# A change to a kernel

A Trainium2 kernel in raw Bass. Each change is traced through the code before it is run; then its result is given, and at the end why.

## The inputs

From the reference program:

~~~python
kernel_name = 'mk_decoder_postln_d1_seqx_r2_33f22c'
~~~

The reference program's inputs, by name, type and shape:

~~~text
x: float32 [8, 100, 512]
ctx_1024: float32 [8, 722, 512]
L0_attn_key: float32 [1024, 4, 512]
L0_attn_value: float32 [1024, 4, 512]
L0_attn_u_w: float32 [1024, 512]
L0_attn_u_b: float32 [1024]
L0_attn_v_w: float32 [1024, 512]
L0_attn_v_b: float32 [1024]
L0_attn_o_w: float32 [512, 1024]
L0_attn_o_b: float32 [512]
L0_attn_pos: float32 [8, 1023]
L0_attn_zero: float32 [8, 1]
L0_attn_neg: float32 [8, 1023]
L0_xattn_Wq: float32 [512, 512]
L0_xattn_bq: float32 [512]
L0_xattn_Wk: float32 [512, 512]
L0_xattn_bk: float32 [512]
L0_xattn_Wv: float32 [512, 512]
L0_xattn_bv: float32 [512]
L0_xattn_Wo: float32 [512, 512]
L0_xattn_bo: float32 [512]
L0_ffn_W1: float32 [8, 2048, 512]
L0_ffn_W2: float32 [8, 512, 2048]
L0_ffn_Wr: float32 [8, 512]
~~~

## The kernel

This version passes the check below. Parts that the changes do not touch are left out, as marked.

~~~python
from collections import namedtuple
import numpy as np
import concourse.bass as bass
from concourse import mybir
F32 = mybir.dt.float32
F32R = mybir.dt.float32r
I32 = mybir.dt.int32
ALU = mybir.AluOpType
ACT = mybir.ActivationFunctionType
AX = mybir.AxisListType.X
P = 128
N, L, D = 8, 100, 512
T = N * L
HT = T // 2
KD = D // P
TILES = -(-T // P)
# ... lines 17 to 24 left out
E, DFF = 8, 2048
CAPS = (240, 240, 240, 240, 240, 184, 152, 128)
CMAX = CAPS[0]
CT = -(-CMAX // P)
CE = CAPS[1]
LATE = (2, 5, 3, 7, 4, 6)
FINAL = len(LATE) - 1
CF = CAPS[LATE[FINAL]]
MAX_OVER = 7
POS1 = MAX_OVER + 1
# ... lines 35 to 40 stand in the diff
HF = CF // 2
AHEAD = 3
NPICK = 9
RING = 4
# ... lines 45 to 47 left out
WO_FROM = 3
WARM = 5
WARM_LAST = 5
WARM_RANK = 9
# ... lines 52 to 60 stand in the diff
FIRST = 12
ORDER = [(1, 0), (1, 1), (2, 0), (1, 2), (2, 1), (1, 3), (2, 2), (2, 3)]
PER = len(ORDER)
EXTRA = 2
FIRST_LOOP = FIRST + PER - 1
TURN = [(1, 0), (2, 3), (1, 1), (2, 0), (1, 2), (2, 1), (1, 3), (2, 2)]
LATE_PIECES = len(LATE) * PER + 1
assert FIRST % RING == 0 and PER % RING == 0
Late = namedtuple("Late", "n")
def rows(t):
    return min(P, T - t * P)
# ... lines 72 to 78 stand in the diff
            offset = top[0]
            top[0] += -(-int(np.prod(shape[1:])) * 4 // 32) * 32
        return nc.alloc_sbuf_tensor_at(name, list(shape), dt, offset=offset)
    FEAT = KD * T * 4
# ... lines 83 to 109 left out
    moe_top = [region_a]
    def sb_moe(name, shape, dt=F32):
        o = moe_top[0]
        moe_top[0] += int(np.prod(shape[1:])) * 4
        assert moe_top[0] <= region_c
        return sb(name, shape, dt, o)
    xg = sb_moe("xg", [P, CT, D])
    xg_cat = sb_moe("xg_cat", [P, KD, 2, CMAX], F32R)
# ... lines 118 to 123 stand in the diff
    final_lo = sb("final_lo", [P, 2, D], F32R, region_a)
    pick_buf = [sb_moe(f"pick{i}", [P, D]) for i in range(4)]
    x2_hi = sb("x2_hi", [P, TILES, D], F32R, region_a + FEAT)
    x2_lo = sb("x2_lo", [P, TILES, D], F32R, region_a + FEAT + TILES * D * 4)
    slot0 = sb("slot0", [P, TILES, CMAX], F32R, region_a + FEAT + 2 * TILES * D * 4)
    assert region_a + FEAT + (2 * D + CMAX) * TILES * 4 <= region_c
# ... lines 130 to 136 left out
    ident = sb("ident", [P, P])
# ... lines 138 to 140 left out
    before = sb("before", [P, P])
# ... lines 142 to 144 left out
    zeros = sb("zeros", [P, D])
# ... lines 146 to 173 left out
    slots = sb("slots", [P, CMAX])
    n_over_blocks = sb("n_over_blocks", [P, 1], I32)
    row1 = sb("row1", [P, TILES], I32)
    row2 = sb("row2", [P, TILES], I32)
    gate1 = sb("gate1", [P, TILES])
    gate2 = sb("gate2", [P, TILES])
    gate_f = sb("gate_f", [P, TILES])
# ... lines 181 to 186 stand in the diff
        o = router_top[0]
        router_top[0] += -(-int(np.prod(shape[1:])) * 4 // 32) * 32
        assert router_top[0] <= region_c + 2 * FEAT
        return sb(name, shape, dt, o)
    S3 = [P, TILES, E]
    logits = sb_router("logits", S3)
    lg_exp = sb_router("lg_exp", S3)
# ... lines 194 to 217 left out
    n_over = sb_router("n_over", [P, E])
    over_sum = sb_router("over_sum", [P, E, E])
    over_end = sb_router("over_end", [P, E])
    jump = sb_router("jump", [P, E])
    past = sb_router("past", [P, POS1, E])
    of_over = sb_router("of_over", [P, POS1])
    at1 = sb_router("at1", [P, TILES])
# ... lines 225 to 230 stand in the diff
    holders = sb("holders", [P, TILES, CF], F32, holders_at)
    bank = nc.alloc_psum_tensor("bank", [P, 8, 512], F32)
    def sem(name):
        return nc.alloc_semaphore(name)
# ... lines 235 to 269 left out
    g1_mm, cross_out, h_sum = early_late("g1_mm"), early_late("cross_out"), early_late("h_sum")
    h_act, h_split_hi, h_split = early_late("h_act"), early_late("h_split_hi"), early_late("h_split")
    g2_mm, y_read, y_out = early_late("g2_mm"), early_late("y_read"), early_late("y_out")
    filled, loop_turned, early_out = sem("filled"), sem("loop_turned"), sem("early_out")
# ... lines 274 to 280 stand in the diff
    out_ready = sem("out_ready")
    out_ready_pool = sem("out_ready_pool")
    dve_step = sem("dve_step")
    V_ORDER = [0, 4, 5, 6, 1, 2, 3]
    X_PARTS = [(slice(0, 2), slice(0, HT)), (slice(2, KD), slice(0, HT)), (slice(0, KD), slice(HT, T))]
# ... lines 286 to 300 left out
    def after(g):
        return Late(g.n + 1) if isinstance(g, Late) else g + 1
    def cap(g):
        return CAPS[LATE[g.n]] if isinstance(g, Late) else CE
    def parts(c):
        n = -(-c // P)
        return [(s, s * c // n, c // n) for s in range(n)]
    def signal(pair, g, shift=0):
        return pair[1] if isinstance(g, Late) and g.n >= shift else pair[0]
# ... lines 310 to 314 left out
    def piece_slot(g, j):
        return (FIRST + ORDER.index(TURN[j])) % RING if is_first(g) else (FIRST_LOOP + j) % RING
# ... lines 317 to 323 left out
    def piece_loaded(g, j):
        slot = piece_slot(g, j)
# ... lines 326 to 337 left out
    def rows_out(n):
        return 16 * sum(len(parts(CAPS[LATE[m - 1]] if m else CE)) for m in range(n + 1))
# ... lines 340 to 342 left out
    with nc.Block() as block:
        @block.sync
        def _(sp):
            def load_piece(i):
                if i >= RING:
                    sp.wait_ge(w_lo, i - RING + 1)
                src = pieces[i] if i < FIRST else ffn_pieces[i - FIRST]
                sp.dma_start(raw[i % RING][:], src).then_inc(w_in[i % RING], 16)
            def load_x(c):
                ks, cols = X_PARTS[c]
                sp.dma_start(x_f[:, ks, cols], x_feat[:, ks, cols]).then_inc(xt_in[c], 16)
            load_x(0)
            sp.dma_start(raw[0][:, 0:1024], pieces[V0][:, 0:1024]).then_inc(v0_in, 16)
            load_x(1)
            sp.dma_start(raw[0][:, 1024:2048], pieces[V0][:, 1024:2048]).then_inc(w_in[0], 16)
            load_x(2)
            sp.dma_start(x[:, 0:FULL, :], x_tok[0:FULL * P].rearrange("(t p) d -> p t d", p=P)).then_inc(x_in, 16)
            sp.dma_start(x[0:LAST, FULL, :], x_tok[FULL * P:T]).then_inc(x_in, 16)
            load_piece(U0)
            sp.dma_start(v_bias[:], v_b.partition_broadcast(P)).then_inc(small_in, 16)
            sp.dma_start(ub_col[:], u_b).then_inc(small_in, 16)
            sp.dma_start(taps[:], mix_taps).then_inc(small_in, 16)
            sp.dma_start(bq_col[:], bq).then_inc(small_in, 16)
            sp.dma_start(bk_col[:], bk).then_inc(small_in, 16)
            sp.dma_start(wr[:], router_w).then_inc(small_in, 16)
            load_piece(U1)
            load_piece(V1)
            sp.dma_start(o_bias[:], o_b.partition_broadcast(P)).then_inc(o_bias_in, 16)
            load_piece(O0)
            sp.wait_ge(zero_set, 1)
            for r0 in range(0, ROWS, P):
                sp.dma_start(routed[r0:r0 + P], zeros[:]).then_inc(zeroed, 16)
# ... lines 375 to 377 left out
            sp.wait_ge(v_biased, 2 * TILES)
            sp.dma_start(att_bias[:], bv_bo.partition_broadcast(P)).then_inc(bias2_in, 16)
            for i in range(CTX1, FIRST):
                load_piece(i)
            def load_first(q):
                i = FIRST + q
                sp.wait_ge(w_lo, i - RING + 1)
                sp.dma_start(raw[i % RING][:], ffn_pieces[q]).then_inc(w_in[i % RING], 16)
            def source(j, mine, behind):
                which, q = TURN[j]
                expert = behind if (which, q) == (2, 3) else mine
                at = ORDER.index((which, q))
                if expert is None:
                    return ffn_pieces[at]
                return ffn_pieces[bass.ds(expert * PER + at, 1)].rearrange("a p n -> (a p) n")
            def load_ahead(g, j, from_):
                slot = piece_slot(g, j)
                sp.wait_ge(*piece_count(w_lo, w_lo_late, g, j - RING, blocks))
                sp.dma_start(raw[slot][:], from_).then_inc((w_in_late if isinstance(g, Late) else w_in)[slot], 16)
            def expert_at(pos):
                at = of_block[0:1, pos:pos + 1] if isinstance(pos, int) else of_block[0:1, bass.ds(pos, 1)]
# ... lines 399 to 405 stand in the diff
                load_first(q)
            sp.wait_ge(blocks_ready, 1)
            blocks = sp.value_load(n_over_blocks[0:1, 0:1], min_val=0, max_val=MAX_OVER) + 2
# ... lines 409 to 411 left out
            with sp.Fori(1, blocks) as g:
# ... lines 413 to 428 left out
            for t in range(TILES):
                if t in ON_POOL:
                    sp.wait_ge(out_ready_pool, ON_POOL.index(t) + 1)
                else:
                    sp.wait_ge(out_ready, t + 1 - sum(u < t for u in ON_POOL))
                sp.dma_start(out[t * P:t * P + rows(t)], x[0:rows(t), t, :]).then_inc(out_done, 16)
            sp.wait_ge(out_done, 16 * TILES)
        @block.gpsimd
        def _(pool):
            pool.memset(ident[:], 0.0).then_inc(consts, 1)
# ... lines 439 to 461 left out
            pool.memset(zeros[:], 0.0).then_inc(zero_set, 1)
# ... lines 463 to 465 left out
            for s in range(E):
                pool.memset(sizes[:, 0, :, s:s + 1], float(CAPS[s])).then_inc(consts, 1)
                pool.memset(sizes[:, 1, :, s:s + 1], float(OFF[s])).then_inc(consts, 1)
            pool.wait_ge(o_bias_in, 16)
            pool.tensor_scalar(o_bias[:], o_bias[:], 0.5, None, ALU.mult).then_inc(half_bias, 1)
# ... lines 471 to 473 left out
            for t in range(TILES):
                a = x[0:rows(t), t, :]
                pool.tensor_tensor(a, a, o_bias[0:rows(t)], ALU.add).then_inc(res1, 1)
            pool.wait_ge(bias2_in, 16)
            pool.wait_ge(x1t_mm, TILES)
            for r, ts in ((P, slice(0, FULL)), (LAST, slice(FULL, TILES))):
                a = x[0:r, ts, :]
                pool.tensor_tensor(a, a, bc(att_bias[0:r, 1:2, :], a.shape), ALU.add).then_inc(res2, 1)
            for n in range(N):
                for r in range(2):
                    pool.wait_ge(s_max, 2 * n + r + 1)
                    s = heads8(probs, n, r)
                    pool.tensor_tensor(s, s, bc(row_max[:, n % 2, 8 * r:8 * r + 8].unsqueeze(2), [L, 8, L]),
                                       ALU.subtract).then_inc(s_sub, 1)
# ... lines 488 to 499 left out
            for t in range(TILES):
                for to in (row1, row2):
                    pool.indirect_dma_start(
                        out=routed, out_offset=bass.IndirectOffsetOnAxis(ap=to[0:rows(t), t:t + 1], axis=0),
                        in_=x[0:rows(t), t, :], in_offset=None).then_inc(scattered, 16)
            pool.wait_ge(scattered, 32 * TILES)
            def gather(g):
# ... lines 507 to 510 left out
                for s, r0, r in parts(cap(g)):
                    at = LATE_ROW[g.n] if isinstance(g, Late) else position(g, blocks) * CE
                    pool.dma_start(xg[0:r, s, :], routed[bass.ds(at + r0, r)]).then_inc(signal(xg_in, g, 1), 16)
# ... lines 514 to 516 left out
            with pool.Fori(1, blocks) as g:
                gather(g + 1)
            for n in range(1, len(LATE)):
                gather(Late(n))
# ... lines 521 to 535 stand in the diff
                pool.tensor_scalar(a, a, less_mean[0:rows(t), t:t + 1], rstd3[0:rows(t), t:t + 1], ALU.add, ALU.mult)\
                    .then_inc(out_ready_pool, 1)
        @block.scalar
        def _(act):
            def split_hi(i):
# ... lines 541 to 543 left out
                act.activation(whi[i % RING][:], raw[i % RING][:], ACT.Copy).then_inc(w_hi, 1)
            def x_hi(c):
                ks, cols = X_PARTS[c]
                act.wait_ge(xt_in[c], 16)
                act.activation(xf_hi[:, ks, cols], x_f[:, ks, cols], ACT.Copy).then_inc(xf_hi_done, 1)
# ... lines 549 to 562 left out
            act.activation(whi[0][:, 0:1024], raw[0][:, 0:1024], ACT.Copy).then_inc(v0_hi, 1)
            x_hi(1)
            act.wait_ge(w_in[0], 16)
            act.activation(whi[0][:, 1024:2048], raw[0][:, 1024:2048], ACT.Copy).then_inc(w_hi, 1)
# ... lines 567 to 611 left out
            def kq(i):
# ... lines 613 to 615 left out
                to, frm = k_feat[:, j, hf * HT:(hf + 1) * HT], bank[:, 6 + i % 2, 0:HT]
                if c:
                    to = q_feat[:, j, :].rearrange("p (n l) -> p n l", n=N)[:, :, hf * L // 2:(hf + 1) * L // 2]
# ... lines 619 to 621 left out
            for i in range(8):
                kq(i)
                if i < TILES:
                    r = rows(i)
                    act.wait_ge(x1t_mm, i + 1)
                    act.activation(x1_hi[:, :, i * P:i * P + r],
                                   bank[:, 4 + i % 2, :].rearrange("p (k c) -> p k c", k=KD)[:, :, 0:r],
                                   ACT.Copy).then_inc(x1t_hi, 1)
# ... lines 630 to 638 left out
            def turned(n, r):
# ... lines 640 to 643 left out
                act.activation(probs_t[:, n % 2, r, :].rearrange("s (j c) -> s j c", j=2),
                               bank[0:L, b:b + 2, 0:G4 * L], ACT.Copy).then_inc(pt_done, 1)
# ... lines 646 to 672 left out
            def x2_out_of_psum(t):
                r = rows(t)
                act.wait_ge(x2t_mm, t + 1)
                act.activation(x2_feat[:, :, t * P:t * P + r],
                               bank[:, 4 + t % 2, :].rearrange("p (k c) -> p k c", k=KD)[:, :, 0:r],
                               ACT.Copy).then_inc(x2t_done, 1)
# ... lines 679 to 683 left out
            def x2_high(t):
                act.activation(x2_hi[0:rows(t), t, :], x[0:rows(t), t, :], ACT.Copy).then_inc(x2_hi_done, 1)
# ... lines 686 to 703 left out
            def xg_halves(g):
                for b in range(2):
                    act.wait_ge(*counted(xgt_mm, g, 2, b + 1, blocks, 1))
                    act.activation(xg_cat[:, 2 * b:2 * b + 2, 0, 0:cap(g)],
                                   bank[:, 6 + b, 0:2 * cap(g)].rearrange("p (k c) -> p k c", k=2), ACT.Copy)\
                       .then_inc(signal(xgt_hi, g, 1), 1)
            def cross_half(g, q, b):
                p, c = 2 * q + b, cap(g)
                act.wait_ge(*counted(g1_mm, g, 8, p + 1, blocks))
                if p >= 2 or not is_first(g):
                    act.wait_ge(*counted(h_sum, g, 8, p - 1, blocks))
                act.activation(cross[:, b, :, 0:c], bank[:, 2 * b:2 * b + 2, c:2 * c], ACT.Copy)\
                   .then_inc(signal(cross_out, g), 1)
            def hidden_silu(g, q, b):
                act.wait_ge(*counted(h_sum, g, 8, 2 * q + b + 1, blocks))
                a = hidden[:, q % 2, 2 * b:2 * b + 2, 0:cap(g)]
                act.activation(a, a, ACT.Silu).then_inc(signal(h_act, g), 1)
            def results_behind(g):
                late = isinstance(g, Late)
                n = len(parts(CAPS[LATE[g.n - 1]] if late and g.n else CE))
                read, stored = y_read[late], y_out[late]
                if late and g.n:
                    act.wait_ge(stored, rows_out(g.n - 1))
                else:
                    act.wait_ge(y_out[0], (blocks if late else g) * 32 - 16)
                act.wait_ge(*counted(g2_mm, g, 4, 0, blocks))
                act.activation(y_sb[:, 0:n, :], bank[:, 4:4 + n, :], ACT.Copy).then_inc(read, 1)
                act.wait_ge(read, g.n + 1 if late else g)
                if late:
# ... lines 733 to 740 stand in the diff
                act.activation(whi[i % RING][:], raw[i % RING][:], ACT.Copy).then_inc(w_hi, 1)
            def hi_ahead(g, j):
                if is_first(g):
                    stream_hi(FIRST + ORDER.index(TURN[j]) + AHEAD)
                    return
                slot = piece_slot(g, j + AHEAD)
                act.wait_ge(*piece_loaded(g, j + AHEAD))
                act.wait_ge(*step_behind(g, j, blocks))
                act.activation(whi[slot][:], raw[slot][:], ACT.Copy)\
                   .then_inc(w_hi_late if isinstance(g, Late) else w_hi, 1)
            def units(g, q, turn=False):
                cross_half(g, q, 0)
                hidden_silu(g, q, 0)
                cross_half(g, q, 1)
                if turn:
                    xg_halves(after(g))
                hidden_silu(g, q, 1)
            def short_units(g, q, turn=False):
# ... lines 759 to 766 left out
                act.wait_ge(*counted(g2_mm, g, 4, q - 1, blocks))
                act.activation(h_hi[:, q % 2, :, 0:c], hidden[:, q % 2, :, 0:c], ACT.Copy)\
                   .then_inc(signal(h_split_hi, g), 1)
            def share_out(part):
                act.wait_ge(share_mm, part + 1)
# ... lines 772 to 774 left out
            def block_of(g, share=None):
                hi_ahead(g, 0)
                units(g, 0)
                if not is_first(g):
                    hi_ahead(g, 1)
                    results_behind(g)
                hi_ahead(g, 2)
                units(g, 1)
                hi_ahead(g, 3)
                hi_ahead(g, 4)
                units(g, 2)
                if share is not None:
                    share_out(share)
                hi_ahead(g, 5)
                hi_ahead(g, 6)
                units(g, 3, turn=True)
                hi_ahead(g, 7)
# ... lines 792 to 803 left out
                    hi_ahead(g, 6)
                short_units(g, 3, turn=not final)
                if not final:
                    hi_ahead(g, 7)
# ... lines 808 to 814 stand in the diff
            for n in range(FINAL):
                if n in SHORT:
                    short_block(Late(n))
# ... lines 818 to 828 stand in the diff
                act.activation(pick_buf[t][0:r, :], x[0:r, t, :], ACT.Square, bias=less_mean[0:r, t:t + 1],
                               accum_out=ssq3[0:r, t:t + 1]).then_inc(ssq_done, 1)
                act.wait_ge(ssq_done, t + 1)
                act.activation(std3_col[0:r, t:t + 1], ssq3[0:r, t:t + 1], ACT.Sqrt, scale=1.0 / D,
                               bias=eps_col[0:r, :]).then_inc(std3, 1)
        @block.vector
        def _(dve):
            steps = [0]
            def link(ins):
                steps[0] += 1
                ins.then_inc(dve_step, 1)
                dve.wait_ge(dve_step, steps[0])
            def f(ap):
                return ap.bitcast(F32)
# ... lines 843 to 851 left out
            def v_scale(g, t):
# ... lines 853 to 856 left out
                dve.scalar_tensor_tensor(v_tok[0:r, t, :], bank[0:r, v_bank(g, t), :],
                                         scale_col[0:r, t:t + 1], v_bias[0:r, g * 512:(g + 1) * 512],
                                         ALU.mult, ALU.add).then_inc(v_biased, 1)
# ... lines 860 to 867 left out
            def gate(g, j):
# ... lines 869 to 877 left out
                dve.tensor_tensor(lo[:, j, :], u_feat[:, j, :], f(hi[:, j, :]), ALU.subtract).then_inc(y_lo, 1)
# ... lines 879 to 931 left out
            def norm_apply(t, std_done, done):
# ... lines 933 to 935 left out
                dve.tensor_scalar(x[0:r, t, :], x[0:r, t, :], mv[0:r, b, 0:1], rstd[0:r, b:b + 1],
                                  ALU.subtract, ALU.mult).then_inc(done, 1)
            def norm_factors(t, std_done, applied, ready):
# ... lines 939 to 943 left out
                dve.scalar_tensor_tensor(shift[0:r, b:b + 1], mv[0:r, b, 0:1], -1.0, rstd[0:r, b:b + 1],
                                         ALU.mult, ALU.mult).then_inc(ready, 1)
# ... lines 946 to 957 left out
            for t in range(TILES):
# ... lines 959 to 962 left out
                dve.tensor_tensor(x1_lo[:, :, t * P:t * P + r],
                                  bank[:, 4 + t % 2, :].rearrange("p (k c) -> p k c", k=KD)[:, :, 0:r],
                                  f(x1_hi[:, :, t * P:t * P + r]), ALU.subtract).then_inc(x1t_lo, 1)
# ... lines 966 to 990 left out
            def attended_lo(n):
                dve.wait_ge(at_hi, n + 1)
                mine = lambda a: a[:].rearrange("p k (l n) -> p k l n", n=N)[:, :, :, n]
                dve.tensor_tensor(mine(att_lo), bank[:, 7, 0:KD * L].rearrange("p (k c) -> p k c", k=KD),
                                  f(mine(att_hi)), ALU.subtract).then_inc(at_lo, 1)
# ... lines 996 to 1043 left out
            def ranked(t0, t1):
# ... lines 1045 to 1061 left out
                dve.scalar_tensor_tensor(sel[:, ts, :], rank[:, ts, :], 1.5, bc(valid[:, ts, :], [P, n, E]),
                                         ALU.is_lt, ALU.mult).then_inc(sel_done, 1)
# ... lines 1064 to 1089 left out
            dve.tensor_tensor(t_a[:], logits[:], col(r_col), ALU.subtract).then_inc(lg_shift, 1)
# ... lines 1091 to 1106 left out
            dve.tensor_scalar(of_block[:, 0:POS1], of_over[:], float(E - 1), None, ALU.min).then_inc(blocks_ready, 1)
# ... lines 1108 to 1118 left out
            with nc.allow_low_precision("whole numbers"):
                dve.tensor_reduce(row1[:], over[:], AX, ALU.add)
                dve.tensor_reduce(row2[:], over2[:], AX, ALU.add).then_inc(rows_ready, 1)
# ... lines 1122 to 1127 left out
            link(dve.tensor_tensor(over2[:], pick2[:], prob[:], ALU.mult))
            dve.tensor_reduce(gate1[:], over[:], AX, ALU.add)
            link(dve.tensor_reduce(gate2[:], over2[:], AX, ALU.add))
            link(dve.tensor_tensor(r_col[:], gate1[:], gate2[:], ALU.add))
            link(dve.reciprocal(r_col2[:], r_col[:]))
            dve.tensor_tensor(gate1[:], gate1[:], r_col2[:], ALU.mult)
            link(dve.tensor_tensor(gate2[:], gate2[:], r_col2[:], ALU.mult))
# ... lines 1135 to 1142 stand in the diff
                dve.tensor_scalar(place_f[:], place_f[:], float(1 - ROW_F), None, ALU.add)
                dve.tensor_tensor(in1[:], in1[:], gate1[:], ALU.mult)
                link(dve.tensor_tensor(in2[:], in2[:], gate2[:], ALU.mult))
                link(dve.tensor_tensor(gate_f[:], in1[:], in2[:], ALU.add))
# ... lines 1147 to 1151 left out
            def lo_ahead(g, j):
                if is_first(g):
                    stream_lo(FIRST + ORDER.index(TURN[j]) + AHEAD)
                    return
                slot = piece_slot(g, j + AHEAD)
                dve.wait_ge(*piece_count(w_hi, w_hi_late, g, j + AHEAD, blocks))
                dve.tensor_tensor(wlo[slot][:], raw[slot][:], f(whi[slot][:]), ALU.subtract)\
                   .then_inc(w_lo_late if isinstance(g, Late) else w_lo, 1)
            def xg_halves(g):
                c = cap(g)
                for b in range(2):
                    dve.wait_ge(*counted(xgt_hi, g, 2, b + 1, blocks, 1))
                    dve.tensor_tensor(xg_cat[:, 2 * b:2 * b + 2, 1, 0:c],
                                      bank[:, 6 + b, 0:2 * c].rearrange("p (k c) -> p k c", k=2),
                                      f(xg_cat[:, 2 * b:2 * b + 2, 0, 0:c]), ALU.subtract)\
                       .then_inc(signal(xgt_lo, g, 1), 1)
            def hidden_sum(g, q, b):
                c = cap(g)
                dve.wait_ge(*counted(cross_out, g, 8, 2 * q + b + 1, blocks))
                dve.tensor_tensor(hidden[:, q % 2, 2 * b:2 * b + 2, 0:c], bank[:, 2 * b:2 * b + 2, 0:c],
                                  cross[:, b, :, 0:c], ALU.add).then_inc(signal(h_sum, g), 1)
            def hidden_halves(g, q):
                half, c = q % 2, cap(g)
                dve.wait_ge(*counted(h_act, g, 8, 2 * q + 2, blocks))
                if q >= 2 or not is_first(g):
                    dve.wait_ge(*counted(g2_mm, g, 4, q - 1, blocks))
                dve.tensor_copy(h_hi[:, half, :, 0:c], hidden[:, half, :, 0:c]).then_inc(signal(h_split_hi, g), 1)
                dve.wait_ge(*counted(h_split_hi, g, 4, q + 1, blocks))
                dve.tensor_tensor(h_lo[:, half, :, 0:c], hidden[:, half, :, 0:c], f(h_hi[:, half, :, 0:c]),
                                  ALU.subtract).then_inc(signal(h_split, g), 1)
            def units(g, q, turn=False):
                hidden_sum(g, q, 0)
                hidden_sum(g, q, 1)
                if turn:
                    xg_halves(after(g))
# ... lines 1187 to 1199 stand in the diff
                last.then_inc(holders_done, 1)
            def block_of(g, extra=None):
                lo_ahead(g, 0)
                units(g, 0)
                if not is_first(g):
                    lo_ahead(g, 1)
                lo_ahead(g, 2)
                units(g, 1)
                lo_ahead(g, 3)
                if extra:
                    extra()
                lo_ahead(g, 4)
                units(g, 2)
                lo_ahead(g, 5)
                lo_ahead(g, 6)
                units(g, 3, turn=True)
                lo_ahead(g, 7)
# ... lines 1217 to 1219 left out
            def short_low(g, q):
                half, c = q % 2, cap(g)
                dve.wait_ge(*counted(h_split_hi, g, 4, q + 1, blocks))
                dve.tensor_tensor(h_lo[:, half, :, 0:c], hidden[:, half, :, 0:c], f(h_hi[:, half, :, 0:c]),
                                  ALU.subtract).then_inc(signal(h_split, g), 1)
            def short_block(g):
# ... lines 1226 to 1232 left out
                lo_ahead(g, 3)
                short_sums(g, 2)
                lo_ahead(g, 4)
                short_low(g, 2)
                lo_ahead(g, 5)
                short_sums(g, 3)
                xg_halves(after(g))
# ... lines 1240 to 1264 stand in the diff
            block_of(0, where_final)
            blocks = dve.value_load(n_over_blocks[0:1, 0:1], min_val=0, max_val=MAX_OVER) + 2
            with dve.Fori(1, blocks) as g:
                block_of(g)
# ... lines 1269 to 1281 stand in the diff
                return steps[0]
            def added_final(t):
                r = rows(t)
                dve.wait_ge(add_mm, t + 1)
                return step(dve.scalar_tensor_tensor(x[0:r, t, :], bank[0:r, OUT_BANK[t], :], gate_f[0:r, t:t + 1],
                                                     x[0:r, t, :], ALU.mult, ALU.add, accum_out=sum3[0:r, t:t + 1]))
            def mean_taken(t, added):
                r = rows(t)
                dve.wait_ge(dve_step, added)
                dve.tensor_scalar(less_mean[0:r, t:t + 1], sum3[0:r, t:t + 1], -1.0 / D, None, ALU.mult).then_inc(mean3, 1)
# ... lines 1292 to 1313 left out
        def _(pe):
            def wh(i, sub=512):
                return (whi[i % RING][:, 0:KD * sub].rearrange("p (k n) -> p k n", k=KD),
                        wlo[i % RING][:, 0:KD * sub].rearrange("p (k n) -> p k n", k=KD))
# ... lines 1318 to 1559 left out
            for t in range(TILES):
# ... lines 1561 to 1564 left out
                w_h, w_l = wh(WO)
# ... lines 1566 to 1595 left out
            def through_w1(g, q):
                j = TURN.index((1, q))
                slot = piece_slot(g, j)
# ... lines 1599 to 1602 left out
                w_h, w_l = wh(slot)
                for ft in range(4):
                    p = 2 * q + ft // 2
                    if ft % 2 == 0 and (p >= 2 or not is_first(g)):
                        pe.wait_ge(*counted(h_sum, g, 8, p - 1, blocks))
                    o = bank[:, 2 * (p % 2) + ft % 2, 0:2 * c]
                    def w_low(k):
                        pe.matmul(o[:, 0:c], w_l[:, k, ft * P:(ft + 1) * P], xg_cat[:, k, 0, 0:c],
                                  start=False, stop=False)
# ... lines 1612 to 1620 left out
                    if ft % 2:
                        mm.then_inc(signal(g1_mm, g), 1)
            def through_w2(g, q, slot, c):
                w = wh(slot)
                for s, r0, r in parts(c):
                    for ft in range(4):
                        mm = mm3(bank[0:r, 4 + s, :], [a[:, q % 2, ft, r0:r0 + r] for a in (h_hi, h_lo)],
                                 [a[:, ft, :] for a in w], q == 0 and ft == 0, q == 3 and ft == 3)
                return mm
            def own_w2(g, q):
                j = TURN.index((2, q))
                pe.wait_ge(*piece_count(w_lo, w_lo_late, g, j, blocks))
                pe.wait_ge(*counted(h_split, g, 4, q + 1, blocks))
                if q == 0 and is_first(g):
# ... lines 1635 to 1641 stand in the diff
                pe.wait_ge(*counted(h_split, g, 4, 0, blocks))
                through_w2(g, 3, piece_slot(g, 1), c).then_inc(signal(g2_mm, g, 1), 1)
            def select_block0():
                c = cap(0)
# ... lines 1646 to 1656 left out
            def turn_rows(g):
# ... lines 1658 to 1662 left out
                for b in range(2):
                    pe.wait_ge(*counted(xgt_lo, g, 2, b - 1, blocks, 1))
                    for k in range(2 * b, 2 * b + 2):
                        for s, r0, r in parts(c):
                            at = (k % 2) * c + r0
                            mm = pe.transpose(bank[:, 6 + b, at:at + r], xg[0:r, s, k * P:(k + 1) * P],
                                              ident[0:r, 0:r])
                    mm.then_inc(signal(xgt_mm, g, 1), 1)
            def share_turned(part):
                pe.wait_ge(holders_done, 1)
                k = HF
                for t in range(TILES):
                    r, at = rows(t), t % 4 * P
                    mm = pe.transpose(bank[0:k, 6 + t // 4, at:at + r], holders[0:r, t, part * k:part * k + k],
                                      ident[0:r, 0:r])
                mm.then_inc(share_mm, 1)
            def block_of(g, share=None, final=False):
                through_w1(g, 0)
                if not is_first(g):
                    last_w2_behind(g)
                through_w1(g, 1)
                own_w2(g, 0)
                if share is not None:
                    share_turned(share)
                through_w1(g, 2)
                own_w2(g, 1)
                through_w1(g, 3)
                if not final:
                    if share is not None:
                        pe.wait_ge(share_out_done, share + 1)
                    turn_rows(after(g))
                own_w2(g, 2)
            select_block0()
            block_of(0)
            blocks = pe.value_load(n_over_blocks[0:1, 0:1], min_val=0, max_val=MAX_OVER) + 2
            with pe.Fori(1, blocks) as g:
                block_of(g)
            for n in range(len(LATE)):
# ... lines 1701 to 1729 stand in the diff
           L0_xattn_Wk, L0_xattn_bk, L0_xattn_Wv, L0_xattn_bv, L0_xattn_Wo, L0_xattn_bo, L0_ffn_W1,
           L0_ffn_W2, L0_ffn_Wr):
    import concourse.bacc as bacc
    from concourse.bass_utils import run_bass_kernel_spmd
# ... lines 1734 to 1770 left out
~~~

## The check

Each version is built for the chip and then run in the instruction-level simulator with its race detector on. The run must end, and the outputs must be finite and agree with the reference within bounds. A version can fail by a data race, a semaphore race, a deadlock, NaN or inf, wrong values, a read of memory that it has not written, or a refusal by the build. The simulator fills memory that was never written with NaN and refuses most reads of bytes that still belong to an earlier tile.

## Change 1, to the kernel above

~~~diff
--- before.py
+++ after.py
@@ -35,6 +35,8 @@
 STEPS_OVER = -(-(T - min(CAPS)) // CE)
 LATE_ROW = [(POS1 + 1) * CE + sum(CAPS[s] for s in LATE[:n]) for n in range(len(LATE))]
 ROW_F = LATE_ROW[FINAL]
+ROW_L = LATE_ROW[FINAL - 1]
+CL = CAPS[LATE[FINAL - 1]]
 OFF = [0, POS1 * CE] + [LATE_ROW[LATE.index(s)] for s in range(2, E)]
 assert POS1 * CE % P == 0
 ROWS = -(-(ROW_F + CF) // P) * P
@@ -52,9 +54,9 @@
 WARM_SLOT = 3
 WARM_FILL = 8
 WARM_DRAIN = 4
-SHARE_IN = (2, 4)
+SHARE_IN = (1, 2)
 SHORT = (3,)
-OUT_BANK = (0, 1, 2, 3, 6, 7, 4)
+OUT_BANK = (4, 5, 6, 7, 0, 1, 2)
 ON_POOL = (0, 2, 4)
 MASKED = -1e30
 V0, U0, U1, V1, O0, O1, WK, CTX0, CTX1, WQ, WV, WO = range(12)
@@ -72,7 +74,8 @@
 def decoder_layer(nc, x_tok, x_feat, pieces, ffn_pieces, u_b, v_b, o_b, mix_taps, bq, bk, bv_bo,
                   router_w, out):
     routed = nc.dram_tensor("routed", (ROWS, D), F32, kind="Internal").ap()
-    expert_out = nc.dram_tensor("expert_out", (ROW_F + 1, D), F32, kind="Internal").ap()
+    expert_out = nc.dram_tensor("expert_out", (ROW_L + 1, D), F32, kind="Internal").ap()
+    late_out = nc.dram_tensor("late_out", (CL + 1, D), F32, kind="Internal").ap()
     top = [-(-nc.sbuf_base // 64) * 64]
     def sb(name, shape, dt=F32, offset=None):
         if offset is None:
@@ -118,6 +121,10 @@
     hidden = sb_moe("hidden", [P, 2, 4, CMAX])
     h_hi = sb_moe("h_hi", [P, 2, 4, CMAX], F32R)
     h_lo = sb_moe("h_lo", [P, 2, 4, CMAX], F32R)
+    h_cat = sb("h_cat", [P, 2, 2, 4, CMAX], F32R, moe_top[0] - 2 * 2 * 4 * CMAX * 4)
+    y_feat = sb("y_feat", [P, KD, CF], F32, moe_top[0] - 3 * 2 * 4 * CMAX * 4)
+    y_cross = sb("y_cross", [P, KD, CF], F32, moe_top[0])
+    assert KD * CF <= 4 * CMAX
     cross = sb_moe("cross", [P, 2, 2, CMAX])
     y_sb = sb_moe("y_sb", [P, CT, D])
     final_hi = sb("final_hi", [P, 2, D], F32R, moe_top[0] - 4 * CT * D)
@@ -181,6 +188,8 @@
     place_f = sb("place_f", [P, TILES])
     from1 = sb("from1", [P, TILES], I32)
     from2 = sb("from2", [P, TILES], I32)
+    from_l = sb("from_l", [P, TILES], I32)
+    gate_l = sb("gate_l", [P, TILES])
     assert top[0] <= nc.sbuf_usable_end, top[0]
     router_top = [region_c]
     def sb_router(name, shape, dt=F32):
@@ -225,6 +234,10 @@
     at2 = sb_router("at2", [P, TILES])
     in1 = sb_router("in1", [P, TILES])
     in2 = sb_router("in2", [P, TILES])
+    late1 = sb_router("late1", [P, TILES])
+    late2 = sb_router("late2", [P, TILES])
+    past1 = sb_router("past1", [P, TILES])
+    past2 = sb_router("past2", [P, TILES])
     share_t = sb_router("share_t", [P, 2, T], F32R)
     holders_at = router_top[0]
     pick_buf += [sb_router(f"pick{i}", [P, D]) for i in range(4, NPICK)]
@@ -274,7 +287,9 @@
     holders_done, share_mm, share_out_done = sem("holders_done"), sem("share_mm"), sem("share_out_done")
     share_done, final_read, final_split, add_mm = (sem(s) for s in
                                                    ("share_done", "final_read", "final_split", "add_mm"))
-    pick_in = [[sem(f"pick_in{t}_{c}") for c in range(2)] for t in range(TILES)]
+    yt_mm, yt_crossed, yt_done, final_turned = (sem(s) for s in ("yt_mm", "yt_crossed", "yt_done", "final_turned"))
+    pick_in = [sem(f"pick_in{i}") for i in range(NPICK)]
+    PICKS = [(t, c) for t in range(TILES) for c in range(2)] + [(t, 2) for t in range(TILES)]
     norm2 = sem("norm2")
     mean3, ssq_done, std3, rstd3_done, out_done = (sem(s) for s in
                                                    ("mean3", "ssq_done", "std3", "rstd3_done", "out_done"))
@@ -399,7 +414,8 @@
                 return sp.value_load(at, min_val=0, max_val=E - 1)
             for q in range(EXTRA):
                 load_first(q)
-            sp.dma_start(expert_out[ROW_F:ROW_F + 1], zeros[0:1, :]).then_inc(y_out[0], 16)
+            sp.dma_start(expert_out[ROW_L:ROW_L + 1], zeros[0:1, :]).then_inc(y_out[0], 16)
+            sp.dma_start(late_out[CL:CL + 1], zeros[0:1, :]).then_inc(filled, 16)
             for r0 in range(0, POS1 * CE, P):
                 sp.dma_start(expert_out[r0:r0 + P], zeros[:]).then_inc(filled, 16)
             for q in range(EXTRA, PER - 1):
@@ -521,15 +537,19 @@
             pool.wait_ge(y_out[0], blocks * 32 - 16)
             pool.sem_inc(early_out, 1)
             pool.wait_ge(early_out, 1)
-            pool.wait_ge(y_out[1], rows_out(FINAL))
-            for i in range(2 * TILES):
-                t, c = divmod(i, 2)
+            pool.wait_ge(y_out[1], rows_out(FINAL - 1))
+            for i, (t, c) in enumerate(PICKS):
+                if i == 2 * TILES:
+                    pool.wait_ge(y_out[1], rows_out(FINAL))
+                    pool.wait_ge(filled, POS1 * CE // P * 16 + 16)
+                if i == 4:
+                    pool.wait_ge(share_mm, 2)
                 if i >= NPICK:
                     pool.wait_ge(share_done, i - NPICK + 1)
                 pool.indirect_dma_start(
-                    out=pick_buf[i % NPICK][0:rows(t), :], out_offset=None, in_=expert_out,
-                    in_offset=bass.IndirectOffsetOnAxis(ap=(from2 if c else from1)[0:rows(t), t:t + 1], axis=0))\
-                    .then_inc(pick_in[t][c], 16)
+                    out=pick_buf[i % NPICK][0:rows(t), :], out_offset=None, in_=late_out if c == 2 else expert_out,
+                    in_offset=bass.IndirectOffsetOnAxis(ap=(from1, from2, from_l)[c][0:rows(t), t:t + 1], axis=0))\
+                    .then_inc(pick_in[i % NPICK], 16)
             for t in ON_POOL:
                 a = x[0:rows(t), t, :]
                 pool.wait_ge(rstd3_done, t + 1)
@@ -733,8 +753,9 @@
                     at = LATE_ROW[g.n - 1] if g.n else POS1 * CE
                 else:
                     at = (position(g, blocks) - 1) * CE
+                to, at = (late_out, 0) if late and g.n == FINAL else (expert_out, at)
                 for s, r0, r in parts(CAPS[LATE[g.n - 1]] if late and g.n else CE):
-                    act.dma_start(expert_out[bass.ds(at + r0, r)], y_sb[0:r, s, :]).then_inc(stored, 16)
+                    act.dma_start(to[bass.ds(at + r0, r)], y_sb[0:r, s, :]).then_inc(stored, 16)
             def stream_hi(i):
                 act.wait_ge(w_in[i % RING], 16 * (i // RING + 1))
                 act.wait_ge(*released(i - RING))
@@ -808,7 +829,7 @@
             xg_halves(0)
             stream_hi(FIRST + 2)
             block_of(0)
-            act.wait_ge(filled, POS1 * CE // P * 16)
+            act.wait_ge(filled, POS1 * CE // P * 16 + 16)
             blocks = act.value_load(n_over_blocks[0:1, 0:1], min_val=0, max_val=MAX_OVER) + 2
             with act.Fori(1, blocks) as g:
                 block_of(g)
@@ -818,11 +839,19 @@
                 else:
                     block_of(Late(n), SHARE_IN.index(n) if n in SHARE_IN else None)
             short_block(Late(FINAL), final=True)
-            for s, r0, r in parts(CF):
-                if s == 0:
-                    act.wait_ge(g2_mm[1], 4 * len(LATE))
+            def final_high(j):
+                act.wait_ge(final_turned, j + 1)
+                if j == 0:
                     act.wait_ge(y_out[1], rows_out(FINAL))
-                act.activation(final_hi[0:r, s, :], bank[0:r, 4 + s, :], ACT.Copy).then_inc(final_read, 1)
+                b = 2 * (j % 2)
+                act.activation(final_hi[0:HF, :, j * P:(j + 1) * P], bank[0:HF, b:b + 2, 0:P], ACT.Copy).then_inc(final_read, 1)
+            act.wait_ge(h_sum[1], 8 * len(LATE))
+            for j in range(KD):
+                act.wait_ge(yt_mm, j + 1)
+                act.activation(y_cross[:, j, :], bank[:, 4 + j, CF:2 * CF], ACT.Copy).then_inc(yt_crossed, 1)
+                if j:
+                    final_high(j - 1)
+            final_high(KD - 1)
             for t in range(TILES):
                 r = rows(t)
                 act.wait_ge(mean3, t + 1)
@@ -1135,8 +1164,8 @@
             def where_final():
                 dve.tensor_copy(at1[:], row1[:])
                 link(dve.tensor_copy(at2[:], row2[:]))
-                dve.tensor_scalar(from1[:], at1[:], float(ROW_F), None, ALU.min)
-                dve.tensor_scalar(from2[:], at2[:], float(ROW_F), None, ALU.min)
+                dve.tensor_scalar(from1[:], at1[:], float(ROW_L), None, ALU.min)
+                dve.tensor_scalar(from2[:], at2[:], float(ROW_L), None, ALU.min)
                 dve.tensor_tensor(in1[:], at1[:], at2[:], ALU.is_gt)
                 dve.tensor_tensor(in2[:], at2[:], at1[:], ALU.is_gt)
                 link(dve.tensor_tensor(place_f[:], at1[:], at2[:], ALU.max))
@@ -1187,13 +1216,27 @@
                 hidden_halves(g, q)
             def add_shares(i0, i1):
                 for i in range(i0, i1):
-                    t, c = divmod(i, 2)
+                    t, c = PICKS[i]
                     r = rows(t)
-                    dve.wait_ge(pick_in[t][c], 16)
+                    dve.wait_ge(pick_in[i % NPICK], 16 * (i // NPICK + 1))
                     if c:
                         dve.wait_ge(share_done, i)
-                    dve.scalar_tensor_tensor(x[0:r, t, :], pick_buf[i % NPICK][0:r, :], (gate2 if c else gate1)[0:r, t:t + 1],
+                    dve.scalar_tensor_tensor(x[0:r, t, :], pick_buf[i % NPICK][0:r, :],
+                                             (gate1, gate2, gate_l)[c][0:r, t:t + 1],
                                              x[0:r, t, :], ALU.mult, ALU.add).then_inc(share_done, 1)
+            def where_late():
+                for at, late, past in ((at1, late1, past1), (at2, late2, past2)):
+                    dve.tensor_scalar(late[:], at[:], float(ROW_L), None, ALU.is_ge)
+                    dve.tensor_scalar(past[:], at[:], float(ROW_F), None, ALU.is_lt)
+                link(dve.memset(gate_l[:], 0.0))
+                dve.tensor_tensor(late1[:], late1[:], past1[:], ALU.mult)
+                link(dve.tensor_tensor(late2[:], late2[:], past2[:], ALU.mult))
+                dve.scalar_tensor_tensor(past1[:], at1[:], float(ROW_L + CL), late1[:], ALU.subtract, ALU.mult)
+                dve.scalar_tensor_tensor(past2[:], at2[:], float(ROW_L + CL), late2[:], ALU.subtract, ALU.mult)
+                dve.tensor_tensor(late1[:], late1[:], gate1[:], ALU.mult)
+                link(dve.tensor_tensor(late2[:], late2[:], gate2[:], ALU.mult))
+                dve.scalar_tensor_tensor(from_l[:], past1[:], float(CL), past2[:], ALU.add, ALU.add)
+                link(dve.tensor_tensor(gate_l[:], late1[:], late2[:], ALU.add))
             def final_holders():
                 for t in range(TILES):
                     last = dve.tensor_scalar(holders[:, t, :], slots[:, 0:CF], place_f[:, t:t + 1], None, ALU.is_equal)
@@ -1240,25 +1283,69 @@
                 lo_ahead(g, 6)
                 short_low(g, 3)
                 lo_ahead(g, 7)
+            def gathering_block(g):
+                lo_ahead(g, 0)
+                units(g, 0)
+                lo_ahead(g, 1)
+                lo_ahead(g, 2)
+                units(g, 1)
+                lo_ahead(g, 3)
+                lo_ahead(g, 4)
+                hidden_sum(g, 2, 0)
+                add_shares(0, 1)
+                hidden_sum(g, 2, 1)
+                add_shares(1, 2)
+                hidden_halves(g, 2)
+                lo_ahead(g, 5)
+                lo_ahead(g, 6)
+                hidden_sum(g, 3, 0)
+                add_shares(2, 3)
+                hidden_sum(g, 3, 1)
+                xg_halves(after(g))
+                hidden_halves(g, 3)
+                lo_ahead(g, 7)
+                add_shares(3, 5)
+            def feat_sum(j):
+                dve.wait_ge(yt_crossed, j + 1)
+                dve.tensor_tensor(y_feat[:, j, :], bank[:, 4 + j, 0:CF], y_cross[:, j, :], ALU.add).then_inc(yt_done, 1)
+            def final_low(j):
+                b = 2 * (j % 2)
+                dve.wait_ge(final_read, j + 1)
+                dve.tensor_tensor(final_lo[0:HF, :, j * P:(j + 1) * P], bank[0:HF, b:b + 2, 0:P],
+                                  f(final_hi[0:HF, :, j * P:(j + 1) * P]), ALU.subtract).then_inc(final_split, 1)
             def final_block(g):
                 lo_ahead(g, 0)
+                add_shares(5, 6)
                 short_sums(g, 0)
+                add_shares(6, 8)
                 short_low(g, 0)
                 lo_ahead(g, 1)
+                add_shares(8, 10)
                 short_sums(g, 1)
                 lo_ahead(g, 2)
                 short_low(g, 1)
+                add_shares(10, 12)
                 lo_ahead(g, 3)
-                add_shares(0, 2)
+                add_shares(12, 14)
                 short_sums(g, 2)
                 lo_ahead(g, 4)
                 short_low(g, 2)
                 lo_ahead(g, 5)
-                add_shares(2, 6)
+                add_shares(14, 16)
                 short_sums(g, 3)
-                add_shares(6, 8)
+                add_shares(16, 17)
                 short_low(g, 3)
-                add_shares(8, 2 * TILES)
+                add_shares(17, 19)
+                feat_sum(0)
+                add_shares(19, 20)
+                feat_sum(1)
+                final_low(0)
+                feat_sum(2)
+                final_low(1)
+                add_shares(20, 21)
+                feat_sum(3)
+                final_low(2)
+                final_low(3)
             dve.wait_ge(w_lo, FIRST + 2)
             xg_halves(0)
             stream_lo(FIRST + 2)
@@ -1269,13 +1356,11 @@
             for n in range(FINAL):
                 if n in SHORT:
                     short_block(Late(n))
+                elif n == FINAL - 1:
+                    gathering_block(Late(n))
                 else:
-                    block_of(Late(n), final_holders if n == 0 else None)
+                    block_of(Late(n), {0: final_holders, 1: where_late}.get(n))
             final_block(Late(FINAL))
-            for s, r0, r in parts(CF):
-                dve.wait_ge(final_read, s + 1)
-                dve.tensor_tensor(final_lo[0:r, s, :], bank[0:r, 4 + s, :], f(final_hi[0:r, s, :]), ALU.subtract)\
-                   .then_inc(final_split, 1)
             def step(ins):
                 steps[0] += 1
                 ins.then_inc(dve_step, 1)
@@ -1635,7 +1720,42 @@
                     pe.wait_ge(rows_ready, 1)
                 elif q == 0:
                     pe.wait_ge(y_read[isinstance(g, Late)], g.n + 1 if isinstance(g, Late) else g)
-                through_w2(g, q, piece_slot(g, j), cap(g)).then_inc(signal(g2_mm, g), 1)
+                if isinstance(g, Late) and g.n == FINAL:
+                    feat_w2(q, piece_slot(g, j), CF).then_inc(g2_mm[1], 1)
+                else:
+                    through_w2(g, q, piece_slot(g, j), cap(g)).then_inc(signal(g2_mm, g), 1)
+            def feat_w2(q, slot, c):
+                w_h, w_l = wh(slot)
+                for j in range(KD):
+                    o = bank[:, 4 + j, 0:2 * c]
+                    dj = slice(j * P, (j + 1) * P)
+                    def w_low(ft):
+                        pe.matmul(o[:, 0:c], w_l[:, ft, dj], h_hi[:, q % 2, ft, 0:c], start=False, stop=False)
+                    for ft in range(4):
+                        last = ft == 3
+                        if last:
+                            w_low(ft)
+                        mm = pe.matmul(o.rearrange("p (x c) -> p x c", x=2), w_h[:, ft, dj],
+                                       h_cat[:, :, q % 2, ft, 0:c], start=(q == 0 and ft == 0), stop=(q == 3 and last))
+                        if not last:
+                            w_low(ft)
+                    if q == 3:
+                        mm.then_inc(yt_mm, 1)
+                        if j:
+                            feat_turned(j - 1)
+                if q == 3:
+                    feat_turned(KD - 1)
+                return mm
+            def feat_turned(j):
+                b = 2 * (j % 2)
+                if j == 0:
+                    pe.wait_ge(h_sum[1], 8 * len(LATE))
+                if j >= 2:
+                    pe.wait_ge(final_split, j - 1)
+                pe.wait_ge(yt_done, j + 1)
+                for s, r0, r in parts(CF):
+                    mm = pe.transpose(bank[0:r, b + s, 0:P], y_feat[:, j, r0:r0 + r], ident[:])
+                mm.then_inc(final_turned, 1)
             def last_w2_behind(g):
                 c = CAPS[LATE[g.n - 1]] if isinstance(g, Late) and g.n else CE
                 pe.wait_ge(*piece_count(w_lo, w_lo_late, g, 1, blocks))
@@ -1701,29 +1821,23 @@
                 block_of(Late(n), SHARE_IN.index(n) if n in SHARE_IN else None, n == FINAL)
             pe.wait_ge(w_lo_late, LATE_PIECES - AHEAD)
             pe.wait_ge(h_split[1], 4 * len(LATE))
-            through_w2(Late(FINAL), 3, piece_slot(Late(FINAL), PER), CF).then_inc(g2_mm[1], 1)
+            feat_w2(3, piece_slot(Late(FINAL), PER), CF)
             def add_final(t, a, s, first, last):
                 r = rows(t)
                 k = HF
                 return pe.matmul(bank[0:r, OUT_BANK[t], :], share_t[0:k, s, t * P:t * P + r], a[0:k, s, :],
                                  start=first, stop=last)
-            pe.wait_ge(h_sum[1], 8 * len(LATE))
-            pe.wait_ge(final_read, 1)
+            pe.wait_ge(yt_done, KD)
+            pe.wait_ge(final_read, KD)
             for t in range(2):
                 add_final(t, final_hi, 0, True, False)
-            pe.wait_ge(final_read, 2)
-            for t in range(2):
                 add_final(t, final_hi, 1, False, False)
-            pe.wait_ge(final_split, 1)
-            add_final(0, final_lo, 0, False, False)
+            pe.wait_ge(final_split, KD)
             for t in range(TILES):
-                if t == 0:
-                    pe.wait_ge(final_split, 2)
-                elif t >= 2:
+                if t >= 2:
                     add_final(t, final_hi, 0, True, False)
                     add_final(t, final_hi, 1, False, False)
-                if t:
-                    add_final(t, final_lo, 0, False, False)
+                add_final(t, final_lo, 0, False, False)
                 add_final(t, final_lo, 1, False, True).then_inc(add_mm, 1)
 def kernel(x, ctx_1024, L0_attn_key, L0_attn_value, L0_attn_u_w, L0_attn_u_b, L0_attn_v_w, L0_attn_v_b,
            L0_attn_o_w, L0_attn_o_b, L0_attn_pos, L0_attn_zero, L0_attn_neg, L0_xattn_Wq, L0_xattn_bq,
~~~

### Trace

1. The diff, hunk by hunk.
- Constants: `ROW_L`, `CL`, `SHARE_IN` (1,2), `OUT_BANK` (4,5,6,7,0,1,2).
- DRAM: `expert_out` shrinks to `ROW_L + 1` rows; `late_out` has `CL + 1`.
- SBUF: `h_cat` overlays `h_hi`/`h_lo`, `y_feat` overlays `hidden`, `y_cross` overlays `cross`; `from_l`, `gate_l`, `late1/2`, `past1/2` are new.
- Semaphores: `yt_mm`, `yt_crossed`, `yt_done`, `final_turned`; `pick_in` is now per slot; `PICKS` has 21 entries.
- sync: zero rows at `ROW_L` and `CL`, the latter on `filled`.
- gpsimd: picks start one block earlier.
- scalar: the last late result goes to `late_out`; `final_high`.
- vector: clamps to `ROW_L`, `where_late`, `gathering_block`, `feat_sum`, `final_low`, a new pick schedule.
- tensor: `feat_w2`, `feat_turned`, reordered `add_final`.

2. Numbers. LATE = (2,5,3,7,4,6), so LATE_ROW[4] = 9·240 + 240+184+240+128 = 2952 = ROW_L. CL = 240, ROW_F = 3192 = ROW_L + CL, CF = 152, HF = 76. `parts(152)` gives (0,0,76),(1,76,76).

3. DRAM rows. Late(4)'s results end at row 2951. Late(5)'s take `(late_out, 0)` and write rows 0..119 and 120..239. Row 2952 and row 240 are zeros. `min(at, ROW_L)` sends every row at or past `ROW_L` to the zero row. No index leaves its tensor.

4. `filled`. The loop issues 1920/128 = 15 DMAs, plus one for `late_out`: 256. Both printed waits use `POS1 * CE // P * 16 + 16` = 256, the whole total, so no partial set meets them. `y_out[0]` still receives one zero-row DMA.

5. Can pool's `wait_ge(y_out[1], rows_out(FINAL - 1))` be met by Late(5)'s stores? `results_behind(Late(5))` first waits on `stored, rows_out(4)`, so those stores are issued only after that count. `expert_out` is then complete and is no longer written while picks 0..13 read it. Picks 14..20 wait on `rows_out(FINAL)` and `filled` before reading `late_out`.

6. Pick slots. Pick 0 uses slot 0 and waits for 16; pick 9 uses slot 0 and waits for 32; pick 20 uses slot 2 and waits for 48. Pool issues pick i after `share_done >= i-8`, so pick i-9 is consumed and its DMA fully counted. Each slot semaphore has one DMA in flight. The DVE ranges run 0,1,2,3,5,6,8,10,12,14,16,17,19,20,21 with no gap. Pick 14+t repeats tile t, and `if c: wait_ge(share_done, i)` covers the read-modify-write of `x`.

7. Do the earlier picks hit `holders`? `pick4` starts at `holders_at`. `if i == 4: wait_ge(share_mm, 2)` holds them until both share transposes have read it. Those are in Late(1) and Late(2), neither of them short; `final_holders` runs in Late(0) and PE waits on `holders_done`. Picks 0..3 have their own `sb_moe` bytes.

8. Does an early pick wait form a cycle? Pick 0 is consumed at q=2 of Late(4). Its data needs Late(4)'s `results_behind`, which scalar runs after q=0 and which needs PE's `last_w2_behind` and the earlier stores. Pick 14 is consumed after `short_low(g, 2)`; the h_hi half of q=2 already needed g2_mm for q=0, which needed `y_read` and hence the copy just before the stores. Pool's gathers for Late(5) precede the picks in its queue and need only Late(4)'s turn, done in Late(3). No cycle appears.

9. `gathering_block` against `units`: sums, `xg_halves(after(g))` and halves keep the order of `block_of`, with the picks in between. All eight `lo_ahead` calls are present.

10. `where_late`. For at1 = 3000: late1 = 1·1, past1 = 3000-3192 = -192, from_l = -192+240+0 = 48 = 3000-2952. With neither late, from_l = 240. At ≥ ROW_F, the `is_lt` flag gives 0. The gate is that of the matching pick. Read-after-write pairs: past1 and past2 are followed by a linked `late2` multiply, and late1 completes before that link. `late1` is rewritten after an unlinked read two instructions before. That is a write after read on one queue; the Trainium skill calls VectorE's queue strict FIFO with a pipeline flush between ops, and its measured hazard is only the stale read after a write. Pool reads `from_l` at i = 14 after `share_done >= 6`, which comes later on DVE.

11. Overlays. `h_hi` and `h_lo` are 7680 bytes each, and `h_cat` starts 15360 below the top, exactly at `h_hi`; index x picks hi or lo. The writers are F32R outputs under the other names at the same address. `y_feat` has 2432 bytes inside hidden half 0 (3840). Its last readers are q=2's splits, and `feat_sum(0)` follows yt_mm, which follows `h_split[1]` of 24. `y_cross` fits in `cross` (3840); scalar waits on `h_sum[1], 48` first.

12. `feat_w2`. Each bank 4+j gets `start` at q=0, ft=0 over 304 columns, before any `w_low`. Columns 0:152 collect Wh·hi + Wl·hi, and 152:304 collect Wh·lo. Could banks 6 and 7 still hold Late(5)'s turned rows? `through_w1` reads the `xg_cat` halves that DVE made from those banks, though its wait lines 1599 to 1602 are left out. Banks 4 and 5 are covered by the `y_read` wait of 6. For q<3 the final matmul carries g2_mm; for q=3 each bank's last carries yt_mm.

13. Final pipeline by hand. PE: bank 4, bank 5, turn 0, bank 6, turn 1, bank 7, turn 2, turn 3. Scalar: cross 0, cross 1, high 0, cross 2, high 1, cross 3, high 2, high 3. DVE: sum 0, sum 1, low 0, sum 2, low 1, sum 3, low 2, low 3. Turn 2 rewrites banks 0 and 1 after `final_split >= 1`; turn 3 rewrites 2 and 3 after `>= 2`. Turn 0 waits on `h_sum[1], 48`, after which banks 0..3 are free. Low 1 needs high 1, which needs turn 1, which needs sum 1. Each wait points backwards.

14. `final_hi` lies on `y_sb`; `final_high(0)` waits on `rows_out(FINAL)`, so the stores have read it. `final_lo` lies on `xg`, whose last transposes are long counted through xgt.

15. `add_final`. Tiles 0 and 1 use banks 4 and 5 after `yt_done` 4, which implies the scalar reads too. Tiles 4..6 use banks 0..2 after `final_split` 4, behind every `final_low` read. All seven banks are distinct, so `added_final` does not collide with a later tile. Its read of `x` follows `add_mm`, which follows `yt_done` 4, issued on DVE after pick 20.

16. Space. The router region grows by 4·32 = 128 bytes and the top by 64; neither total can be formed from the printed lines.

17. Weighing. No wait, bank or index fails. The riskiest new access is the reuse of banks 0..3 by the transposes while scalar and DVE still drain them; `pe.wait_ge(final_split, j - 1)` closes it. What remains is the unlinked `late1` rewrite, the F32R read through `h_cat` and the unseen space totals. The forecast is a pass.

Verdict before the run: it passes the check (chance of passing: 80 in 100).

### Result

The version read memory that it had not written, or went out of bounds.

~~~text
RuntimeError: Attempt to read data for sbuf tensor h_cat_87 (id: 44) accessed memory that's potentially conflicting with
  - h_hi_85 (line 84, 
~~~

## Trying a fix

The message, cut after "(line 84, ", names a read through `h_cat_87` of bytes conflicting with `h_hi_85`. The change allocates `h_cat` at `moe_top[0] - 2 * 2 * 4 * CMAX * 4`, 15360 bytes below the top. That is exactly where `h_hi` (7680 bytes) starts, followed by `h_lo`. `short_units` and `short_low` write the halves under those two names, and nothing writes `h_cat`. The first big matmul of `feat_w2` then reads `h_cat[:, :, q % 2, ft, 0:c]`, so its bytes still belong to `h_hi`. The `h_cat` allocation set this off. Matching addresses and waits are not enough: writer and reader must use one tensor, as with `xg_cat`. Making the halves views of it mends every access at once. `y_feat`, `y_cross`, `final_hi` and `final_lo` are written under the name they are read by.

~~~diff
--- before.py
+++ after.py
@@ -120,7 +120,7 @@
     xg_cat = sb_moe("xg_cat", [P, KD, 2, CMAX], F32R)
     hidden = sb_moe("hidden", [P, 2, 4, CMAX])
-    h_hi = sb_moe("h_hi", [P, 2, 4, CMAX], F32R)
-    h_lo = sb_moe("h_lo", [P, 2, 4, CMAX], F32R)
-    h_cat = sb("h_cat", [P, 2, 2, 4, CMAX], F32R, moe_top[0] - 2 * 2 * 4 * CMAX * 4)
+    h_cat = sb_moe("h_cat", [P, 2, 2, 4, CMAX], F32R)
+    h_hi = h_cat[:, 0, :, :, :]
+    h_lo = h_cat[:, 1, :, :, :]
     y_feat = sb("y_feat", [P, KD, CF], F32, moe_top[0] - 3 * 2 * 4 * CMAX * 4)
     y_cross = sb("y_cross", [P, KD, CF], F32, moe_top[0])
~~~

Every write and read of the halves now belongs to `h_cat`, so the refusal should go. The allocation takes the same 15360 bytes, so `y_feat`, `cross` and the space totals stay where they were. Indexing a view again is already done on rearranged views of `bank`. The remaining risks are a left-out use of `h_hi` that needs a tensor, and a later fault in the pick schedule, `where_late` or the final pipeline, which this refusal may have hidden. Chance of passing: 82 in 100.

The patched version passed the check.

The run confirms that the refusal is gone and that no further fault in the pick schedule, `where_late` or the final pipeline stops the check; the patched version was not run on a chip. The patch moves no byte and adds no wait, so the program does the same as before and only the check is quiet. It gives up nothing of the change. The left-out lines cannot write `h_cat` either, since the change brings in that name and does not touch those lines.

## Why change 1 failed

The stated check decides the case: most reads of bytes that still belong to an earlier tile are refused, this matmul's read among them. Before the change, the matmuls read `h_hi` and `h_lo` under the names that the splits wrote.

Only the checker objects: the strides agree within a partition, and `pe.wait_ge(*counted(h_split, g, 4, q + 1, blocks))`, or `h_split[1]` at 24 for q = 3, orders the read. The failing version was not run on a chip.

The trace in hindsight. Step 11 went wrong. It reached the right place and wrote "The writers are F32R outputs under the other names at the same address", then closed on matching bytes and dtype. It assumed that equal addresses suffice. It also listed `y_feat` and `y_cross` beside `h_cat` without drawing the distinction: `feat_sum` writes `y_feat` and the scalar copy writes `y_cross` before either is read.

Step 17 named "the F32R read through `h_cat`" among what remains, yet called the bank reuse the riskiest new access and forecast a pass. The patched version passes with those banks and waits unchanged.

To carry over. When a change places a second SBUF tensor over existing ones and reads it, check that the bytes it reads were last written under that tensor's own name or a view of it. Matching addresses and semaphore order do not satisfy this checker; slices of one allocation do.
